# A change to a kernel

A Trainium2 kernel in raw Bass. Each change is traced through the code before it is run; then its result is given, and at the end why.

## The inputs

From the reference program:

~~~python
kernel_name = 'mk_conv_seq_d2_conv_nchw64_r4_22c021'
~~~

The reference program's inputs, by name, type and shape:

~~~text
x: float32 [8, 16, 64, 64]
L0_conv_ln_w: float32 [16]
L0_conv_ln_b: float32 [16]
L0_conv_dw_w: float32 [16, 1, 3, 3]
L0_conv_dw_b: float32 [16]
L0_conv_eca_w1: float32 [1, 1, 3]
L0_conv_eca_w2: float32 [1, 1, 3]
L0_conv_eca_w3: float32 [1, 1, 3]
L0_conv_eca_wc: float32 [1, 3, 3]
L0_conv_wq: float32 [16, 16]
L0_conv_wk: float32 [16, 16]
L0_conv_wv: float32 [16, 16]
L0_conv_down_w: float32 [8, 1, 2, 2]
L0_conv_down_b: float32 [8]
L0_conv_sa_w: float32 [1, 16]
L0_conv_sa_b: float32 [1]
L0_conv_po_w: float32 [16, 16]
L0_conv_po_b: float32 [16]
L1_conv_w_off: float32 [27, 16, 3, 3]
L1_conv_b_off: float32 [27]
L1_conv_w: float32 [16, 16, 3, 3]
L1_conv_b: float32 [16]
L1_conv_gamma: float32 [16]
L1_conv_beta: float32 [16]
~~~

## The kernel

This version passes the check below. Parts that the changes do not touch are left out, as marked.

~~~python
from contextlib import ExitStack
import numpy as np
import concourse.bass as bass
from concourse import mybir
F32 = mybir.dt.float32
BF16 = mybir.dt.bfloat16
ALU = mybir.AluOpType
ACT = mybir.ActivationFunctionType
AX = mybir.AxisListType
B, C, H, W = 8, 16, 64, 64
HW = H * W
P = B * C
WS = 8
NWR = H // WS
CS = C // 2
SCALE = CS ** -0.5
SHIFT = WS // 2
HE = H + SHIFT
K1 = WS * WS
K2 = (WS // 2) ** 2
CH = 512
NCH = HW // CH
RPC = CH // W
KK = 9
OC = 3 * KK
PAIRS = B // 2
BR = 4
NR = 2 * BR + 1
TOP = BR + 1
NBLK = -(-H // NR)
IR = TOP + NBLK * NR
LN_EPS, BN_EPS = 1e-6, 1e-5
FOLD = 27
AHEAD = NCH
_WCOLS = [("wq", C), ("wk", C), ("wv", C), ("po", C), ("sa", 1), ("woff", KK * OC), ("w", KK * C),
          ("ln_w", 1), ("ln_b", 1), ("dw_b", 1), ("po_b", 1), ("dw", KK), ("down", 4), ("down_b", 1),
          ("b", 1), ("gamma", 1), ("beta", 1)]
_RCOLS = [("w1", 3), ("w2", 3), ("w3", 3), ("wc", 9), ("sa_b", 1)]
_CCOLS = [("ident", P), ("eps_ln", 1), ("eps_bn", 1), ("bmask", B), ("bmod", PAIRS), ("h0", B), ("h1", B), ("ec", C), ("wide", 2 * P - B), ("spread", 4 * P), ("bmt", P), ("osum", P),
          ("negx", 1), ("kxadd", 1), ("xg", CH), ("jrel", NR),
          ("jabs", NBLK * NR), ("yabs", H * KK)]
def _columns(spec):
    at, out = 0, {}
    for name, n in spec:
        out[name] = (at, at + n)
        at += n
    return out, at
WCOL, NWC = _columns(_WCOLS)
RCOL, NRC = _columns(_RCOLS)
CCOL, NCC = _columns(_CCOLS)
def constants():
    c = np.zeros((P, NCC), np.float32)
    def put(name, a):
        c[:a.shape[0], CCOL[name][0]:CCOL[name][1]] = a.reshape(a.shape[0], -1)
# ... lines 55 to 71 left out
    put("jrel", np.tile(np.arange(NR) - float(BR), (P, 1)))
    put("jabs", np.tile(np.arange(NBLK * NR) * 1.0, (P, 1)))
    y, k = np.meshgrid(np.arange(H), np.arange(KK), indexing="ij")
    put("yabs", np.tile((y + k // 3 - 1.0).reshape(1, -1), (P, 1)))
# ... lines 76 to 83 left out
def build(nc, x, wpack, rpack, boff, consts, selc, out):
    ctx = ExitStack()
    with ctx:
        def sb(name, shape, dt=F32):
            return ctx.enter_context(nc.sbuf_tensor(name, shape, dt))
        def sem(name):
            return ctx.enter_context(nc.semaphore(name))
        px_dram = nc.dram_tensor("px_scratch", (B, 3, KK, HW), BF16, kind="Internal").ap()
# ... lines 92 to 98 left out
        MEAN, WQ, WK, WV, PO, SA = range(6)
# ... lines 100 to 102 left out
        rs = two[:, 0, CH:CH + HW // C]
        small = sb("small", [P, 64])
        ecab = sb("ecab", [B, 128])
        flag = sb("flag", [1, 1], mybir.dt.int32)
        def cutter(name, n):
            region, at = sb(name, [P, n]), [0]
            def cut(k):
                if k is None:
                    at[0] = 0
                    return None
                at[0] += k
                assert at[0] <= n, (name, at[0], n)
                return region[:, at[0] - k:at[0]]
            return cut
# ... lines 117 to 142 left out
        on = cut2(2 * P).rearrange("p (u k) -> p u k", u=2)
# ... lines 144 to 149 left out
        py = x0t[:, 0:H * PAIRS * KK]
        ab = x0t[:, H * PAIRS * KK:H * PAIRS * KK + 2 * KK * W].rearrange("p (u k) -> p u k", u=2)
        x0 = x0t[:, :]
        PS = ctx.enter_context(nc.psum_tensor("PS", [P, 8, 512], F32))
        def w_(name):
            return wr[:, WCOL[name][0]:WCOL[name][1]]
        def r_(name):
            return rp[:, RCOL[name][0]:RCOL[name][1]]
        def c_(name, parts=P):
            return cst[0:parts, CCOL[name][0]:CCOL[name][1]]
        def grid(flat, c):
            return flat.rearrange("p (r c) -> p r c", c=c)
# ... lines 162 to 170 left out
        def mid(ap, n):
            return ap.unsqueeze(1).to_broadcast([ap.shape[0], n, ap.shape[1]])
        def end(ap, n):
            return ap.unsqueeze(len(ap.shape)).to_broadcast(list(ap.shape) + [n])
        def done(n, per=1):
            return (n + 3) * per
        def free(n, per=1):
            return (n + 1) * per
# ... lines 179 to 201 left out
        px_in, px_ready, row_out, fold_ready = sem("px_in"), sem("px_ready"), sem("row_out"), sem("fold_ready")
        is_ready, im_ready, im_out = sem("is_ready"), sem("im_ready"), sem("im_out")
        ad_ready, aa_ready, ar_ready, aw_ready = sem("ad_ready"), sem("aa_ready"), sem("ar_ready"), sem("aw_ready")
        bc_ready, ab_ready, wt_ready, t_ready = sem("bc_ready"), sem("ab_ready"), sem("wt_ready"), sem("t_ready")
        u_ready, os_ready = sem("u_ready"), sem("os_ready")
        off_max, off_row, off_step, flag_ready = sem("off_max"), sem("off_row"), sem("off_step"), sem("flag_ready")
        abs_ready, part_ready = sem("abs_ready"), sem("part_ready")
        ob_ready, ot2_ready, z_ready, bn_step = sem("ob_ready"), sem("ot2_ready"), sem("z_ready"), sem("bn_step")
        bn_sum, bn_mean, bn_sq, bn_var, bn_std, bn_aff = [sem("bn_" + n) for n in "sum mean sq var std aff".split()]
        f_ready, r_ready, stored = sem("f_ready"), sem("r_ready"), sem("stored")
        def branches(eng, streams, passes):
            eng.wait_ge(flag_ready, 1)
            large = eng.value_load(flag[0:1, 0:1], min_val=0, max_val=1)
            with eng.If(large == 0):
                streams()
                eng.nop()
            with eng.Else():
                with eng.Fori(0, PAIRS) as g:
                    with eng.Fori(0, NBLK) as band:
                        passes(g * NBLK + band, g, band)
                eng.nop()
        def stream(eng, pair):
            def chunks(f):
                f(0, 0)
                with eng.Fori(0, (NCH - 2) // 2) as i:
                    f(2 * i + 1, 1)
                    f(2 * i + 2, 0)
                f(NCH - 1, 1)
            with eng.Fori(0, PAIRS - 1) as g:
                pair(g, False, chunks)
            pair(PAIRS - 1, True, chunks)
        block = ctx.enter_context(nc.Block())
        LAST = 2
# ... lines 235 to 249 left out
                sp.wait_ge(xs_in, 64 * (j + 1))
                sp.sem_inc(xs_ready, 1)
            sp.sem_inc(px_done, 2)
            with sp.Fori(0, NCH // 2) as step:
                i = step * 2
                for u in range(2):
                    n = i + u
                    sp.wait_ge(lo_ready, done(n))
                    for b in range(B):
                        row, h = OC * (b % PAIRS) + KK, b // PAIRS
                        sp.dma_start(px_dram[b, :, :, bass.ds(n * CH, CH)].rearrange("s k c -> k s c"),
                                     spl[row:row + KK, u, :, h * CH:(h + 1) * CH]).then_inc(px_stored[u], 16)
                    sp.wait_ge(px_stored[u], 16 * B * (step + 1))
                    sp.sem_inc(px_done, 1)
            def load_px(count, g, first, n):
                for h in range(2):
                    sp.dma_start(sx[3 * KK * h:3 * KK * (h + 1), bass.ds(first, n)],
                                 px_dram[bass.ds(g + h * PAIRS, 1), :, :, bass.ds(first, n)].rearrange("b s k c -> (b s k) c")).then_inc(px_in, 16)
                sp.wait_ge(px_in, 32 * count + 32)
                sp.sem_inc(px_ready, 1)
            def all_px():
                with sp.Fori(0, NCH) as c:
                    load_px(c, 0, c * CH, CH)
                def next_px(g):
                    with sp.Fori(0, NCH) as c:
                        sp.wait_ge(bc_ready, done(g * H + c * RPC + RPC - 1))
                        load_px((g + 1) * NCH + c, g + 1, c * CH, CH)
                with sp.Fori(0, PAIRS - 1) as g:
                    next_px(g)
            def pass_px(p, g, band):
                sp.wait_ge(bc_ready, p * H + LAST)
                load_px(p, g, 0, HW)
            branches(sp, all_px, pass_px)
            with sp.Fori(0, 4) as n:
                sp.wait_ge(r_ready, n + 1)
                sp.dma_start(out.rearrange("b c h w -> (b c) (h w)")[:, bass.ds(n * 1024, 1024)],
                             z[:, bass.ds(n * 1024, 1024)]).then_inc(stored, 16)
            sp.wait_ge(stored, 64)
        @block.gpsimd
        def _(pool):
            pool.memset(v0, 0.0).then_inc(pads_ready, 1)
            pool.memset(xp[:, :], 0.0).then_inc(pads_ready, 1)
            pool.wait_ge(ln_ready, done(NCH - 1))
            pool.tensor_copy(xe3[:, H:HE, 0:W], xe3[:, 0:SHIFT, 0:W]).then_inc(ext_ready, 1)
            pool.wait_ge(ext_ready, 1)
            pool.tensor_copy(xe3[:, :, W:HE], xe3[:, :, 0:SHIFT]).then_inc(ext_ready, 1)
            pool.sem_inc(staged, 4)
            pool.wait_ge(k_out, done(NCH - 1))
            pool.wait_ge(q_out, done(NCH - 1))
            pool.wait_ge(v_out, done(NCH - 1))
            pool.wait_ge(down_step, 8 * NCH)
            with pool.Fori(0, 32 // 2) as step:
                i = step * 2
                for u in range(2):
                    n = i + u
                    pool.wait_ge(vt_ready, free(n))
                    pool.sem_inc(pool_turn, 1)
                    pool.tensor_tensor(
                        kb[:, u].rearrange("p w (b k) -> p w b k", b=B),
                        kw[:, bass.ds(n * 2 * K1, 2 * K1)].rearrange("p (w k) -> p w k", w=2).unsqueeze(2).to_broadcast([P, 2, B, K1]),
                        mid(c_("h0"), 2).unsqueeze(3).to_broadcast([P, 2, B, K1]), ALU.mult).then_inc(staged, 1)
                    pool.tensor_tensor(
                        kvb[:, u].rearrange("p w t (b k) -> p (w t) b k", b=B),
                        kv[:, bass.ds(n * 4 * K2, 4 * K2)].rearrange("p (w k) -> p w k", w=4).unsqueeze(2).to_broadcast([P, 4, B, K2]),
                        mid(c_("h1"), 4).unsqueeze(3).to_broadcast([P, 4, B, K2]), ALU.mult).then_inc(staged, 1)
            pool.wait_ge(ye_out, done(31))
            pool.tensor_copy(ye3[:, 0:SHIFT, SHIFT:HE], ye3[:, H:HE, SHIFT:HE]).then_inc(yext_ready, 1)
            pool.wait_ge(yext_ready, 1)
            pool.tensor_copy(ye3[:, 0:H, 0:SHIFT], ye3[:, 0:H, W:HE]).then_inc(yext_ready, 1)
            pool.sem_inc(gx_ready, 2)
            with pool.Fori(0, NCH // 2) as step:
                for u in range(2):
                    n = 2 * step + u
                    pool.wait_ge(sg_ready, done(n))
                    pool.sem_inc(pool_turn, 1)
                    pool.tensor_tensor(two[:, u, CH:], two[:, u, CH:], x1[:, bass.ds(n * CH, CH)], ALU.mult).then_inc(gx_ready, 1)
            pool.sem_inc(rest_ready, 2)
            pool.memset(wt, 0.0).then_inc(zeros_ready, 1)
            with pool.Fori(0, NCH // 2) as step:
                i = step * 2
                for u in range(2):
                    n = i + u
                    pool.wait_ge(hi_ready, done(n))
                    pool.wait_ge(lo_ready, n + 2)
                    pool.sem_inc(pool_turn, 1)
                    pool.tensor_tensor(rest, two[0:PAIRS * OC, u, :], spl[0:PAIRS * OC, u, 0, :], ALU.subtract).then_inc(rest_ready, 1)
            pool.wait_ge(om_ready, done(NCH - 1, 2))
            pool.memset(img4[:, 0:TOP], 0.0).then_inc(zeros_ready, 1)
            pool.memset(img4[:, TOP + H:IR], 0.0).then_inc(zeros_ready, 1)
            pool.sem_inc(ad_ready, 2)
            pool.sem_inc(aw_ready, 2)
            pool.sem_inc(fold_ready, 2)
            pool.wait_ge(tr_ready, done(NCH - 1))
            pool.wait_ge(py_out, done(NCH - 1, 2))
            pool.wait_ge(mk_out, done(NCH - 1, 2))
            def stage(g, yc, u, h):
                pool.tensor_tensor(
                    two[:, u, :].rearrange("p (r h c) -> p r h c", h=2, c=W)[:, :, h, :],
                    xp3[:, bass.ds(RPC * yc + 1, RPC), 1:1 + W],
                    c_("bmask")[:, bass.ds(g + h * PAIRS, 1)].unsqueeze(2).to_broadcast([P, RPC, W]),
                    ALU.mult).then_inc(is_ready, 1)
            def difference(g, yc, rows_of_band):
                rows = bass.ds(RPC * yc, RPC)
                pool.tensor_tensor(
                    aw4[:, rows],
                    py4[:, rows, bass.ds(g, 1), :].rearrange("p r g k -> p (r g) k").unsqueeze(3).to_broadcast([P, RPC, KK, NR]),
                    mid(rows_of_band, RPC).unsqueeze(2).to_broadcast([P, RPC, KK, NR]), ALU.subtract).then_inc(ad_ready, 1)
            def modulate(n, g, yc):
                rows = bass.ds(RPC * yc, RPC)
                pool.wait_ge(ar_ready, done(n))
                pool.sem_inc(pool_turn, 1)
                pool.tensor_tensor(
                    aw4[:, rows], aw4[:, rows],
                    mk4[:, rows, bass.ds(g, 1), :].rearrange("p r g k -> p (r g) k").unsqueeze(3).to_broadcast([P, RPC, KK, NR]),
                    ALU.mult).then_inc(aw_ready, 1)
            def tables_ahead():
                pool.wait_ge(zeros_ready, 3)
                difference(0, 0, c_("jrel"))
                modulate(0, 0, 0)
                def pair(g, last, chunks):
                    def chunk(c, u, end=False):
                        s = g * NCH + c
                        for r in range(RPC):
                            pool.wait_ge(u_ready, done(s * RPC + r))
                            pool.sem_inc(pool_turn, 1)
                            pool.tensor_tensor(uu[:, r % 4, FOLD:2 * FOLD, :], uu[:, r % 4, FOLD:2 * FOLD, :],
                                               uu[:, r % 4, 0:FOLD, :], ALU.add).then_inc(fold_ready, 1)
                            if r == 0 and not last:
                                pool.wait_ge(bc_ready, done(s * RPC))
                                pool.sem_inc(pool_turn, 1)
                            if r in (1, 2) and not last:
                                stage(g + 1, c, u, r - 1)
                            nxt = (g + 1, 0) if end else (g, c + 1)
                            if r == 0 and not (last and end):
                                difference(*nxt, c_("jrel"))
                            if r == 6 and not (last and end):
                                modulate(s + 1, *nxt)
                    chunks(lambda c, u: chunk(c, u, isinstance(c, int) and c == NCH - 1))
                stream(pool, pair)
            def tables(p, g, band):
                pool.wait_ge(zeros_ready, 3)
                for yc in range(NCH):
                    pool.wait_ge(im_ready, free(NCH + p * NCH + yc))
                    pool.sem_inc(pool_turn, 1)
                    for h in range(2):
                        stage(g, yc, yc % 2, h)
                pool.wait_ge(abs_ready, 1)
                pool.wait_ge(u_ready, p * H + LAST)
                pool.sem_inc(pool_turn, 1)
                for yc in range(NCH):
                    difference(g, yc, c_("jabs")[:, bass.ds(band * NR, NR)])
                for yc in range(NCH):
                    modulate(p * NCH + yc, g, yc)
            branches(pool, tables_ahead, tables)
        @block.vector
        def _(dve):
            v = nc.vector
            for s, n in ((xc_ready, 2), (xn_ready, 2),
                         (max_ready, 4), (sub_ready, 4), (sum_ready, 4), (rcp_ready, 2), (on_ready, 4),
                         (yc_ready, 2), (tt_ready, 2), (xl_ready, 2), (om_out, 4),
                         (is_ready, 4), (mid_ready, 2), (lo_ready, 2), (u_ready, 2), (os_ready, 2), (ob_ready, 4)):
                dve.sem_inc(s, n)
            dve.wait_ge(w_in, 80)
            bm = c_("bmask")
            v.tensor_scalar(bd[:, MEAN, :].rearrange("p (b c) -> p b c", b=B), end(bm, C), 1.0 / C, None, ALU.mult).then_inc(bd_ready, 1)
            for slot, name in ((WQ, "wq"), (WK, "wk"), (WV, "wv"), (PO, "po")):
                v.tensor_tensor(bd[:, slot, :].rearrange("p (b c) -> p b c", b=B), mid(w_(name), B), end(bm, C), ALU.mult).then_inc(bd_ready, 1)
            v.tensor_scalar(bd[:, SA, :].rearrange("p (b c) -> p b c", b=B), end(bm, C), w_("sa"), None, ALU.mult).then_inc(bd_ready, 1)
            for h in range(2):
                part = slice(64 * h, 64 * (h + 1))
                v.tensor_tensor(
                    woff[part, 0:3].rearrange("p t (b k) -> p t b k", b=PAIRS),
                    w_("woff")[part, 3 * h * OC:3 * (h + 1) * OC].rearrange("p (t k) -> p t k", k=OC).unsqueeze(2).to_broadcast([64, 3, PAIRS, OC]),
                    mid(c_("bmod")[part], 3).unsqueeze(3).to_broadcast([64, 3, PAIRS, OC]), ALU.mult).then_inc(bd_ready, 1)
            v.tensor_tensor(
                woff[:, 3:6].rearrange("p t (b k) -> p t b k", b=PAIRS),
                w_("woff")[:, 6 * OC:9 * OC].rearrange("p (t k) -> p t k", k=OC).unsqueeze(2).to_broadcast([P, 3, PAIRS, OC]),
                mid(c_("bmod"), 3).unsqueeze(3).to_broadcast([P, 3, PAIRS, OC]), ALU.mult).then_inc(bd_ready, 1)
            v.tensor_copy(selb[:, :, :].rearrange("p k m -> p (k m)"), two[0:2 * 3 * KK, :, :].rearrange("p a b -> p (a b)")[:, 0:KK * P]).then_inc(bd_ready, 1)
            v.tensor_scalar(bcol[:, :], bcol[:, :], c_("kxadd", PAIRS * OC), None, ALU.add).then_inc(bd_ready, 1)
            v.memset(ecab[:, :], 0.0).then_inc(bd_ready, 1)
            dve.wait_ge(bd_ready, 12)
            def deviations(n, u):
                rows = bass.ds(n * RPC, RPC)
                dve.wait_ge(mu_ready, done(n))
                v.tensor_tensor(xe3[:, rows, 0:W], x03[:, rows, :], grid(PS[:, u, :], W), ALU.subtract).then_inc(xc_ready, 1)
            def normalise(n, u):
                rows = bass.ds(n * RPC, RPC)
                dve.wait_ge(rb_ready, done(n))
                v.tensor_tensor(xe3[:, rows, 0:W], xe3[:, rows, 0:W], grid(PS[:, u, :], W), ALU.mult).then_inc(xn_ready, 1)
            with dve.Fori(0, NCH // 2) as step:
                for u in range(2):
                    deviations(2 * step + u, u)
            dve.wait_ge(std_ready, 1)
            v.reciprocal(rs, rs).then_inc(rstd_ready, 1)
            dve.wait_ge(sq_ready, done(NCH - 1))
            with dve.Fori(0, NCH // 2) as step:
                for u in range(2):
                    normalise(2 * step + u, u)
            def halve(n):
                dve.wait_ge(v_out, done(n))
                dve.wait_ge(k_out, done(n))
                for tap in range(4):
                    for t, src in enumerate((kw, vw)):
                        o = kv4[:, bass.ds(NWR * n, NWR), t, :].rearrange("p w (r s) -> p w r s", r=4)
                        s4 = src[:, bass.ds(n * CH, CH)].rearrange("p (w r a s b) -> p a b w r s", r=4, a=2, s=4, b=2)[:, tap // 2, tap % 2]
                        if tap == 0:
                            ins = v.tensor_scalar(o, s4, w_("down")[:, 0:1], w_("down_b") if t == 0 else 0.0, ALU.mult, ALU.add)
                        else:
                            dve.wait_ge(down_step, 8 * n + 2 * tap - 1 + t)
                            ins = v.scalar_tensor_tensor(o, s4, w_("down")[:, tap:tap + 1], o, ALU.mult, ALU.add)
                        ins.then_inc(down_step, 1)
            with dve.Fori(0, NCH) as n:
                halve(n)
            def scores(n, u):
                dve.wait_ge(s_ready, done(n))
                s0 = PS[:, u, :].rearrange("p (b k) -> p b k", b=B)
                s1 = PS[:, 2, 0:P].rearrange("p (b k) -> p b k", b=B)
                v.reduce_max(sm[:, u, 0, 0:B], s0, axis=AX.X).then_inc(max_ready, 1)
                v.reduce_max(sm[:, u, 0, B:2 * B], s1, axis=AX.X).then_inc(max_ready, 1)
                dve.wait_ge(pt_ready, free(n))
                dve.wait_ge(max_ready, done(n, 2))
                v.tensor_tensor(ee[:, u, 0:B * K1].rearrange("p (b k) -> p b k", b=B), s0,
                                end(sm[:, u, 0, 0:B], K1), ALU.subtract).then_inc(sub_ready, 1)
                v.tensor_tensor(ee[:, u, B * K1:].rearrange("p (b k) -> p b k", b=B), s1,
                                end(sm[:, u, 0, B:2 * B], K2), ALU.subtract).then_inc(sub_ready, 1)
            def sums(n, u):
                dve.wait_ge(exp_ready, done(n))
                v.reduce_sum(sm[:, u, 1, 0:B], ee[:, u, 0:B * K1].rearrange("p (b k) -> p b k", b=B), axis=AX.X).then_inc(sum_ready, 1)
                v.reduce_sum(sm[:, u, 1, B:2 * B], ee[:, u, B * K1:].rearrange("p (b k) -> p b k", b=B), axis=AX.X).then_inc(sum_ready, 1)
                dve.wait_ge(sum_ready, done(n, 2))
                v.reciprocal(sm[:, u, 2, :], sm[:, u, 1, :]).then_inc(rcp_ready, 1)
                dve.wait_ge(rcp_ready, done(n))
                dve.wait_ge(o_ready, done(n))
                dve.wait_ge(ot_ready, free(n))
                for hd in range(2):
                    v.tensor_tensor(on[:, u, :].rearrange("p (b c) -> p b c", b=B)[:, :, CS * hd:CS * (hd + 1)],
                                    PS[:, 3, hd * P:(hd + 1) * P].rearrange("p (b c) -> p b c", b=B)[:, :, CS * hd:CS * (hd + 1)],
                                    end(sm[:, u, 2, B * hd:B * (hd + 1)], CS), ALU.mult).then_inc(on_ready, 1)
            taps = [(0, 0)] + [(dy, dx) for dy in (-1, 0, 1) for dx in (-1, 0, 1) if (dy, dx) != (0, 0)]
            def conv_taps(which, row, rows, before):
                for t in which:
                    dy, dx = taps[t]
                    wcol = w_("dw")[:, 3 * (dy + 1) + dx + 1:3 * (dy + 1) + dx + 2]
                    if isinstance(row, int) and row == 0 and dy < 0:
                        continue
                    skip = isinstance(row, int) and row + rows == H and dy > 0
                    ca, cb = max(0, -dx), W - max(0, dx)
                    src = xe3[:, bass.ds(row + dy, rows - skip), ca + dx:cb + dx]
                    dst = x13[:, bass.ds(row, rows - skip), ca:cb]
                    if t == 0:
                        ins = v.tensor_scalar(dst, src, wcol, w_("dw_b"), ALU.mult, ALU.add)
                    else:
                        dve.wait_ge(conv_step, before + (t if not (isinstance(row, int) and row == 0 and t > 3) else t - 3))
                        ins = v.scalar_tensor_tensor(dst, src, wcol, dst, ALU.mult, ALU.add)
                    ins.then_inc(conv_step, 1)
            for n in range(4):
                scores(n, n % 2)
                conv_taps(range(3 * n, min(KK, 3 * n + 3)), 0, 1, 0)
                if n >= 1:
                    sums(n - 1, (n - 1) % 2)
            with dve.Fori(1, NWR) as i:
                for jj, which in enumerate((range(0, 3), range(3, 5), range(5, 7), range(7, 9))):
                    scores(4 * i + jj, jj % 2)
                    conv_taps(which, WS * i - WS + 1, WS, KK * i - 3)
                    sums(4 * i + jj - 1, (jj - 1) % 2)
            sums(31, 1)
            conv_taps(range(KK), H - WS + 1, WS - 1, KK * NWR - 3)
            dve.wait_ge(conv_step, KK * (NWR + 1) - 3)
            v.reduce_sum(small[:, 0:1], x1[:, (H - WS + 1) * W:], axis=AX.X).then_inc(eca_step, 1)
            dve.wait_ge(eca_step, 1)
            v.tensor_scalar(small[:, 16:32], c_("ec"), small[:, 0:1], None, ALU.mult).then_inc(eca_step, 1)
            dve.wait_ge(eca_sum, 1)
            v.tensor_scalar(ecab[:, 4:20], PS[0:B, 6, 0:C], 1.0 / HW, None, ALU.mult).then_inc(eca_step, 1)
            dve.wait_ge(eca_step, 3)
            steps = 3
            for t in range(3):
                for j, d in enumerate((1, 2, 4)):
                    zz = ecab[:, 33 + 20 * j:33 + 20 * j + C]
                    src = ecab[:, 4 + (t - 1) * d:4 + (t - 1) * d + C]
                    wc = r_("w%d" % (j + 1))[0:B, t:t + 1]
                    if t == 0:
                        ins = v.tensor_scalar(zz, src, wc, None, ALU.mult)
                    else:
                        dve.wait_ge(eca_step, steps - 2)
                        ins = v.scalar_tensor_tensor(zz, src, wc, zz, ALU.mult, ALU.add)
                    ins.then_inc(eca_step, 1)
                    steps += 1
            for j in range(3):
                for t in range(3):
                    src = ecab[:, 32 + 20 * j + t:32 + 20 * j + t + C]
                    wc = r_("wc")[0:B, 3 * j + t:3 * j + t + 1]
                    acc = ecab[:, 92:92 + C]
                    dve.wait_ge(eca_step, steps)
                    if j == t == 0:
                        ins = v.tensor_scalar(acc, src, wc, None, ALU.mult)
                    else:
                        ins = v.scalar_tensor_tensor(acc, src, wc, acc, ALU.mult, ALU.add)
                    ins.then_inc(eca_step, 1)
                    steps += 1
            dve.wait_ge(eca_step, steps)
            v.tensor_copy(ecab[:, 92:92 + C], ecab[:, 92:92 + C]).then_inc(eca_pre, 1)
            dve.wait_ge(eca_back, 1)
            v.tensor_tensor(small[:, 32:48], PS[:, 6, 32:48], c_("ec"), ALU.mult).then_inc(eca_step, 1)
            dve.wait_ge(eca_step, steps + 1)
            v.reduce_sum(small[:, 1:2], small[:, 32:48], axis=AX.X).then_inc(eca_step, 1)
            dve.wait_ge(eca_step, steps + 2)
            dve.wait_ge(yext_ready, 2)
            def yc_(n, u):
                dve.wait_ge(po_ready, free(n))
                v.tensor_scalar(grid(two[:, u, 0:CH], W), ye3[:, bass.ds(n * RPC, RPC), 0:W],
                                small[:, 1:2], w_("down_b"), ALU.mult, ALU.add).then_inc(yc_ready, 1)
            def mix(n, u):
                dve.wait_ge(gx_ready, done(n))
                v.tensor_tensor(two[:, u, 0:CH], two[:, u, 0:CH], two[:, u, CH:], ALU.add).then_inc(tt_ready, 1)
            def residual(n, u):
                dve.wait_ge(po_ready, done(n))
                v.scalar_tensor_tensor(xp3[:, bass.ds(n * RPC + 1, RPC), 1:1 + W], grid(PS[:, 2 + u, :], W), w_("po_b"),
                                       x03[:, bass.ds(n * RPC, RPC), :], ALU.add, ALU.add).then_inc(xl_ready, 1)
            yc_(0, 0)
            yc_(1, 1)
            mix(0, 0)
            with dve.Fori(0, (NCH - 2) // 2) as step:
                for u in range(2):
                    n = 2 * step + u + 1
                    yc_(n + 1, u)
                    mix(n, 1 - u)
                    residual(n - 1, u)
            mix(NCH - 1, 1)
            residual(NCH - 2, 0)
            residual(NCH - 1, 1)
            with dve.Fori(0, NCH // 2) as step:
                i = step * 2
                for u in range(2):
                    n = i + u
                    dve.wait_ge(om_ready, done(n, 2))
                    dve.wait_ge(tr_ready, free(n))
                    dve.wait_ge(rest_ready, free(n))
                    for h in range(2):
                        v.scalar_tensor_tensor(two[0:PAIRS * OC, u, h * CH:(h + 1) * CH], PS[0:PAIRS * OC, 2 * h + u, :],
                                               bcol[:, :], c_("xg", PAIRS * OC), ALU.add, ALU.add).then_inc(om_out, 1)
                    dve.wait_ge(rest_ready, done(n))
                    v.tensor_copy(spl[0:PAIRS * OC, u, 1, :], rest).then_inc(mid_ready, 1)
                    dve.wait_ge(mid_ready, done(n))
                    v.tensor_tensor(spl[0:PAIRS * OC, u, 2, :], rest, spl[0:PAIRS * OC, u, 1, :], ALU.subtract).then_inc(lo_ready, 1)
            def stage(n, u):
                dve.wait_ge(im_ready, free(n))
                for h in range(2):
                    v.tensor_tensor(
                        two[:, u, :].rearrange("p (r h c) -> p r h c", h=2, c=W)[:, :, h, :],
                        xp3[:, bass.ds(RPC * n + 1, RPC), 1:1 + W],
                        c_("bmask")[:, h * PAIRS:h * PAIRS + 1].unsqueeze(2).to_broadcast([P, RPC, W]),
                        ALU.mult).then_inc(is_ready, 1)
            dve.wait_ge(tr_ready, done(NCH - 1))
            stage(0, 0)
            stage(1, 1)
            dve.wait_ge(py_out, done(NCH - 1, 2))
            v.tensor_reduce(small[:, 10:11], py, AX.X, ALU.max, apply_absolute_value=True).then_inc(off_max, 1)
            stage(2, 0)
            stage(3, 1)
            dve.wait_ge(off_row, 1)
            v.reduce_max(small[0:1, 11:12], PS[0:1, 3, 0:P], axis=AX.X).then_inc(off_step, 1)
            dve.wait_ge(off_step, 1)
            v.tensor_scalar(flag[:, :], small[0:1, 11:12], float(BR), None, ALU.is_gt).then_inc(flag_ready, 1)
            with dve.Fori(2, NCH // 2) as step:
                for u in range(2):
                    stage(2 * step + u, u)
            def products(n, y, u, u4):
                dve.wait_ge(t_ready, done(n))
                v.tensor_tensor(
                    uu[:, u4].rearrange("p (b a) o -> p b a o", b=3), PS[:, 3 * u:3 * u + 3, 0:432].rearrange("p b (a o) -> p b a o", o=C),
                    aw4[:, bass.ds(y, 1), :, :].rearrange("p y (b k) j -> p (y b) (k j)", b=3).unsqueeze(3).to_broadcast([P, 3, 3 * NR, C]),
                    ALU.mult).then_inc(u_ready, 1)
            def total(y, g):
                return os4[:, bass.ds(y, 1), bass.ds(g, 1), :].rearrange("p y g o -> p (y g o)")
            def interpolate_all():
                def pair(g, last, chunks):
                    def add(n, y, u):
                        dve.wait_ge(fold_ready, done(n))
                        v.tensor_reduce(total(y, g), uu[:, u, FOLD:, :].rearrange("p a o -> p o a"), AX.X, ALU.add).then_inc(os_ready, 1)
                    def chunk(c, u):
                        s = g * NCH + c
                        dve.wait_ge(aw_ready, done(s))
                        for r in range(RPC):
                            products(s * RPC + r, c * RPC + r, r % 2, r % 4)
                            if r > 0 or not isinstance(c, int) or c > 0:
                                add(s * RPC + r - 1, c * RPC + r - 1, (r - 1) % 4)
                    chunks(chunk)
                    add(g * H + H - 1, H - 1, 3)
                stream(dve, pair)
            def interpolate(p, g, band):
                with dve.Fori(0, H // RPC) as step:
                    y0 = step * RPC
                    dve.wait_ge(aw_ready, p * NCH + NCH + LAST)
                    for r in range(RPC):
                        u = r % 2
                        y = y0 + r
                        n = p * H + y
                        products(n, y, u, u)
                        dve.wait_ge(u_ready, done(n))
                        dve.wait_ge(os_ready, n + LAST)
                        v.tensor_reduce(small[:, 16:32], uu[:, u].rearrange("p a o -> p o a"), AX.X, ALU.add).then_inc(part_ready, 1)
                        dve.wait_ge(part_ready, n + 1)
                        v.tensor_tensor(total(y, g), total(y, g), small[:, 16:32], ALU.add).then_inc(os_ready, 1)
            dve.wait_ge(flag_ready, 1)
            large = dve.value_load(flag[0:1, 0:1], min_val=0, max_val=1)
            with dve.If(large == 0):
                interpolate_all()
                dve.wait_ge(os_ready, done(PAIRS * H - 1))
            with dve.Else():
                dve.wait_ge(px_done, done(NCH - 1))
                v.memset(osam, 0.0).then_inc(off_step, 1)
                dve.wait_ge(off_step, 2)
                v.tensor_tensor(py4, py4, c_("yabs").rearrange("p (r k) -> p r k", k=KK).unsqueeze(2).to_broadcast([P, H, PAIRS, KK]),
                                ALU.add).then_inc(abs_ready, 1)
                with dve.Fori(0, PAIRS) as g:
                    with dve.Fori(0, NBLK) as band:
                        interpolate(g * NBLK + band, g, band)
                dve.wait_ge(os_ready, done(NBLK * PAIRS * H - 1))
            with dve.Fori(0, NCH // 2) as step:
                i = step * 2
                for u in range(2):
                    n = i + u
                    dve.wait_ge(ot2_ready, free(n))
                    for h in range(2):
                        v.tensor_copy(two[:, u, :].rearrange("p (r h c) -> p r h c", h=2, c=W)[:, :, h, :],
                                      osam[:, bass.ds(n * CH, CH)].rearrange("p (r c) -> p r c", c=W)).then_inc(ob_ready, 1)
            dve.wait_ge(z_ready, done(NCH - 1, 2))
            v.reduce_sum(small[:, 2:3], small[:, 8:16], axis=AX.X).then_inc(bn_sum, 1)
            dve.wait_ge(bn_mean, 1)
            v.tensor_scalar(small[:, 4:5], PS[:, 2, 0:1], -1.0 / (B * HW), None, ALU.mult).then_inc(bn_step, 1)
            dve.wait_ge(bn_std, 1)
            v.reciprocal(small[:, 6:7], small[:, 6:7]).then_inc(bn_step, 1)
            dve.wait_ge(bn_step, 2)
            v.tensor_tensor(small[:, 6:7], small[:, 6:7], w_("gamma"), ALU.mult).then_inc(bn_step, 1)
            dve.wait_ge(bn_step, 3)
            v.scalar_tensor_tensor(small[:, 7:8], small[:, 4:5], small[:, 6:7], w_("beta"), ALU.mult, ALU.add).then_inc(bn_aff, 1)
            with dve.Fori(0, 4) as n:
                dve.wait_ge(f_ready, n + 1)
                zc = z[:, bass.ds(n * 1024, 1024)]
                v.tensor_tensor(grid(zc, W), grid(zc, W), xp3[:, bass.ds(n * 16 + 1, 16), 1:1 + W], ALU.add).then_inc(r_ready, 1)
        @block.scalar
        def _(act):
            a = nc.scalar
            act.dma_start(wr[:, :], wpack).then_inc(w_in, 16)
            act.dma_start(rp[:, :], rpack.to_broadcast([P, NRC])).then_inc(w_in, 16)
            act.dma_start(bcol[:, :], boff).then_inc(w_in, 16)
            for s, n in ((k_out, 2), (q_staged, 4), (ln_ready, 2), (sq_ready, 2), (q_out, 2), (v_out, 2), (exp_ready, 2), (vt_out, 6), (pt_out, 4),
                         (ye_out, 2), (sg_ready, 2), (hi_ready, 2), (row_out, 2), (mk_out, 4), (py_out, 4), (im_out, 6), (ab_ready, 4), (wt_ready, 4), (aa_ready, 2), (ar_ready, 2), (z_ready, 4)):
                act.sem_inc(s, n)
            def squares(n, u):
                act.wait_ge(xc_ready, done(n))
                act.wait_ge(var_ready, free(n))
                act.sem_inc(act_turn, 1)
                a.activation(grid(two[:, u, 0:CH], W), xe3[:, bass.ds(n * RPC, RPC), 0:W], ACT.Square).then_inc(sq_ready, 1)
            def affine(n):
                rows = xe3[:, bass.ds(n * RPC, RPC), 0:W]
                act.wait_ge(xn_ready, done(n))
                act.sem_inc(act_turn, 1)
                a.activation(rows, rows, ACT.Identity, bias=w_("ln_b"), scale=w_("ln_w")).then_inc(ln_ready, 1)
            act.wait_ge(bd_ready, 12)
            squares(0, 0)
            squares(1, 1)
            with act.Fori(1, NCH // 2) as step:
                for u in range(2):
                    squares(2 * step + u, u)
            act.wait_ge(var_ready, done(NCH - 1))
            a.activation(rs, PS[:, 2, 0:HW // C], ACT.Sqrt, bias=c_("eps_ln")).then_inc(std_ready, 1)
            with act.Fori(0, NCH) as n:
                affine(n)
            with act.Fori(0, NCH // 2) as step:
                i = step * 2
                for u in range(2):
                    n = i + u
                    act.wait_ge(qkv_ready, done(n))
                    for dst, bank, s in ((kw, 2 + u, k_out), (vw, 4 + u, v_out), (qw, u, q_out)):
                        a.activation(dst[:, bass.ds(n * CH, CH)].rearrange("p (j r c) -> p r j c", j=NWR, r=WS),
                                     PS[:, bank, :].rearrange("p (r j c) -> p r j c", j=NWR, r=WS), ACT.Copy).then_inc(s, 1)
            def values(n, u):
                act.wait_ge(vt_ready, done(n))
                act.wait_ge(o_ready, free(n))
                for h in range(2):
                    a.activation(v0[64 * h:64 * (h + 1), u, :, :, h, :],
                                 PS[64 * h:64 * (h + 1), 4, 0:256].rearrange("p (w a b c) -> p w a b c", w=2, a=4, b=2)[:, :, :, h, :],
                                 ACT.Copy).then_inc(vt_out, 1)
                a.activation(v1[:, u].rearrange("p w k -> p (w k)"), PS[:, 4, 256:512], ACT.Copy).then_inc(vt_out, 1)
            def exps(n, u):
                act.wait_ge(sub_ready, done(n, 2))
                a.activation(ee[:, u, :], ee[:, u, :], ACT.Exp, scale=SCALE).then_inc(exp_ready, 1)
            def probs(n, u):
                act.wait_ge(pt_ready, done(n))
                act.wait_ge(o_ready, free(n))
                a.activation(pts[:, u, 0:4, :].rearrange("p t k -> p (t k)"), PS[:, 6, :], ACT.Copy).then_inc(pt_out, 1)
                a.activation(pts[:, u, 4, :], PS[:, 7, 0:P], ACT.Copy).then_inc(pt_out, 1)
            def write(n, row, col):
                act.wait_ge(ot_ready, done(n))
                for_rows = ye3[:, bass.ds(row, WS), col:col + 2 * WS] if not isinstance(row, int) else ye3[:, row:row + WS, col:col + 2 * WS]
                a.activation(for_rows.rearrange("p r (w c) -> p w r c", w=2),
                             PS[:, 5, 0:P].rearrange("p (w r c) -> p w r c", w=2, r=WS), ACT.Copy).then_inc(ye_out, 1)
            act.wait_ge(pads_ready, 2)
            def stage(n, u):
                act.wait_ge(vt_ready, free(n))
                act.sem_inc(act_turn, 1)
                a.activation(qs[:, u], qw[:, bass.ds(n * 2 * K1, 2 * K1)].rearrange("p (w k) -> p w k", w=2), ACT.Copy).then_inc(q_staged, 1)
                a.activation(vs[:, u], vw[:, bass.ds(n * 2 * K1, 2 * K1)].rearrange("p (w k) -> p w k", w=2).unsqueeze(2).to_broadcast([P, 2, 2, K1]),
                             ACT.Copy).then_inc(q_staged, 1)
# ... lines 756 to 768 left out
            def four(i, last):
                for jj in range(4):
                    n = 4 * i + jj
                    probs(n - 1, (jj - 1) % 2)
                    values(n, jj % 2)
                    if not last or jj < 3:
                        stage(n + 1, (jj + 1) % 2)
                    exps(n, jj % 2)
                    write(n - 2, WS * i + SHIFT - (WS if jj < 2 else 0), 16 * ((jj - 2) % 4) + SHIFT)
# ... lines 778 to 783 left out
            act.wait_ge(conv_step, KK * NWR - 3)
            a.activation(x1[:, 0:(H - WS + 1) * W], x1[:, 0:(H - WS + 1) * W], ACT.Copy, accum_out=small[:, 3:4]).then_inc(x1_sum, 1)
            act.wait_ge(x1_sum, 1)
            a.activation(small[:, 48:64], c_("ec"), ACT.Copy, scale=small[:, 3:4]).then_inc(x1_sum, 1)
            act.wait_ge(eca_pre, 1)
            a.activation(ecab[:, 108:108 + C], ecab[:, 92:92 + C], ACT.Sigmoid).then_inc(eca_gate, 1)
# ... lines 790 to 811 left out
            def row(n, u, slot=None):
                act.wait_ge(bc_ready, done(n))
                a.activation(ab[:, u, 0:320], PS[:, 6, 0:320], ACT.Abs, bias=c_("negx")).then_inc(ab_ready, 1)
                a.activation(ab[:, u, 320:576], PS[:, 7, 0:256], ACT.Abs, bias=c_("negx")).then_inc(ab_ready, 1)
                act.wait_ge(t_ready, free(n))
                act.wait_ge(ab_ready, done(n, 2))
                for h in range(2):
                    a.activation(wt[W * h:W * (h + 1), u, :, W * h:W * (h + 1)],
                                 ab[W * h:W * (h + 1), u, :].rearrange("p (k c) -> p k c", k=KK), ACT.Relu, bias=1.0, scale=-1.0).then_inc(wt_ready, 1)
                    if slot is None or h == 1:
                        continue
                    a.activation(img4[:, bass.ds(slot, 1)].rearrange("p r k o -> p (r k o)"), PS[:, 7, 256:400], ACT.Copy).then_inc(row_out, 1)
            def image_chunk(n, yc, u):
                act.wait_ge(im_ready, done(n))
                act.sem_inc(act_turn, 1)
                for b, k in enumerate((3, 3, 2)):
                    a.activation(img4[:, bass.ds(RPC * yc + TOP + 3 * b, k)], PS[:, 4 * u + b, 0:144 * k].rearrange("p (r k o) -> p r k o", k=KK, o=C),
                                 ACT.Copy).then_inc(im_out, 1)
            def hat(n, yc, stage):
                rows = aw4[:, bass.ds(RPC * yc, RPC)].rearrange("p r k j -> p (r k j)")
                act.wait_ge((ad_ready, aa_ready)[stage], done(n))
                act.sem_inc(act_turn, 1)
                if stage == 0:
                    a.activation(rows, rows, ACT.Abs).then_inc(aa_ready, 1)
                else:
                    a.activation(rows, rows, ACT.Relu, bias=1.0, scale=-1.0).then_inc(ar_ready, 1)
# ... lines 838 to 840 left out
                def pair(g, last, chunks):
                    def chunk(c, u):
                        s = g * NCH + c
                        first, end = (isinstance(c, int) and c == e for e in (0, NCH - 1))
                        for r in range(RPC):
                            slot = TOP + H - RPC + r if first else None if last else c * RPC + (TOP - RPC + r)
                            row(s * RPC + r, r % 2, slot)
                            if r in (4, 6) and not (last and end):
                                hat(s + 1, 0 if end else c + 1, (r - 4) // 2)
                    chunks(chunk)
                stream(act, pair)
            def weights(p, g, band):
                act.wait_ge(t_ready, p * H + LAST)
                for yc in range(NCH):
                    image_chunk(NCH + p * NCH + yc, yc, yc % 2)
                for stage in range(2):
                    for yc in range(NCH):
                        hat(p * NCH + yc, yc, stage)
                with act.Fori(0, H // RPC) as step:
                    for r in range(RPC):
                        row(p * H + step * RPC + r, r % 2)
# ... lines 862 to 866 left out
            with act.Fori(0, NCH // 2) as step:
                i = step * 2
                for u in range(2):
                    n = i + u
                    act.wait_ge(ot2_ready, done(n))
                    for h in range(2):
                        part = slice(64 * h, 64 * (h + 1))
                        a.activation(z[part, bass.ds(n * CH, CH)].rearrange("p (b r c) -> p b r c", b=2, c=W),
                                     PS[part, 2 * u:2 * u + 2, :].rearrange("p b (r h c) -> p b r h c", h=2, c=W)[:, :, :, h, :],
                                     ACT.Identity, bias=w_("b")[part], accum_out=small[part, bass.ds(n + 8, 1)]).then_inc(z_ready, 1)
            act.wait_ge(z_ready, done(NCH - 1, 2))
            act.wait_ge(bn_step, 1)
            a.activation(aw[:, 0:HW], z, ACT.Square, bias=small[:, 4:5], accum_out=small[:, 5:6]).then_inc(bn_sq, 1)
            act.wait_ge(bn_var, 1)
            a.activation(small[:, 6:7], PS[:, 2, 1:2], ACT.Sqrt, bias=c_("eps_bn"), scale=1.0 / (B * HW)).then_inc(bn_std, 1)
            act.wait_ge(bn_aff, 1)
            with act.Fori(0, 4) as n:
                zc = z[:, bass.ds(n * 1024, 1024)]
                a.activation(zc, zc, ACT.Relu, bias=small[:, 7:8], scale=small[:, 6:7]).then_inc(f_ready, 1)
        @block.tensor
        def _(pe):
            def mm(o, l, r, start=True, stop=True):
                return nc.tensor.matmul(o, l, r, start=start, stop=stop)
            for s, n in ((rb_ready, 2), (mu_ready, 2), (var_ready, 2), (qkv_ready, 2), (s_ready, 2), (vt_ready, 2), (pt_ready, 2), (o_ready, 2),
                         (ot_ready, 2), (gate_ready, 2), (po_ready, 2), (om_ready, 4), (tr_ready, 2), (im_ready, 2), (bc_ready, 2),
                         (t_ready, 2), (ot2_ready, 2)):
                pe.sem_inc(s, n)
            pe.wait_ge(x_in, 16)
            pe.wait_ge(bd_ready, 12)
            def means(n, u):
                pe.wait_ge(xc_ready, free(n))
                mm(PS[:, u, :], bd[:, MEAN, :], x0[:, bass.ds(n * CH, CH)]).then_inc(mu_ready, 1)
            def variances(n, u):
                pe.wait_ge(sq_ready, done(n))
                for q in (2 * n, 2 * n + 1):
                    at = CCOL["wide"][0] + P - B - B * q
                    ins = mm(PS[:, 2, 0:HW // C], cst[:, at:at + P], two[:, u, HW // C * (q % 2):HW // C * (q % 2 + 1)],
                             start=q == 0, stop=q == C - 1)
                ins.then_inc(var_ready, 1)
# ... lines 906 to 932 left out
            def scores(n, u):
                pe.wait_ge(staged, done(n, 2))
                pe.wait_ge(q_staged, done(n, 2))
                pe.wait_ge(sub_ready, 2 * n + 4)
                for w in range(2):
                    mm(PS[64 * w:64 * (w + 1), u, :], qs[:, u, w, :], kb[:, u, w, :])
                    ins = mm(PS[64 * w:64 * (w + 1), 2, 0:P], qs[:, u, w, :], kvb[:, u, w, 0, :])
                ins.then_inc(s_ready, 1)
            def values(n, u):
                pe.wait_ge(vt_out, 3 * n + 6)
                for w in range(2):
                    nc.tensor.transpose(PS[:, 4, w * P:(w + 1) * P], vs[:, u, w].rearrange("p d k -> p (d k)"), ident)
                    ins = nc.tensor.transpose(PS[:, 4, 256 + w * P:256 + (w + 1) * P], kvb[:, u, w, 1, :], ident)
                ins.then_inc(vt_ready, 1)
            def probs(n, u):
                pe.wait_ge(exp_ready, done(n))
                pe.wait_ge(pt_out, 2 * n + 4)
                for t in range(5):
                    ins = nc.tensor.transpose(PS[:, 6, P * t:P * (t + 1)] if t < 4 else PS[:, 7, 0:P], ee[:, u, P * t:P * (t + 1)], ident)
                ins.then_inc(pt_ready, 1)
            def attend(n, u):
                pe.wait_ge(pt_out, done(n, 2))
                pe.wait_ge(vt_out, done(n, 3))
                pe.wait_ge(on_ready, 2 * n + 4)
                for w in range(2):
                    part = slice(64 * w, 64 * (w + 1))
                    for t in range(4):
                        mm(PS[part, 3, 32 * t:32 * (t + 1)], pts[:, u, t, part],
                           v0[:, u, w, t].rearrange("p b c -> p (b c)"))
                    ins = mm(PS[part, 3, P:2 * P], pts[:, u, 4, part], v1[:, u, w, :])
                ins.then_inc(o_ready, 1)
            def back(n, u):
                pe.wait_ge(on_ready, done(n, 2))
                pe.wait_ge(ye_out, n + 2)
                nc.tensor.transpose(PS[:, 5, 0:P], on[:, u, :], ident).then_inc(ot_ready, 1)
# ... lines 968 to 990 left out
            pe.wait_ge(x1_sum, 2)
            mm(PS[0:B, 6, 0:C], c_("bmask"), small[:, 16:32], stop=False)
            mm(PS[0:B, 6, 0:C], c_("bmask"), small[:, 48:64], start=False).then_inc(eca_sum, 1)
            pe.wait_ge(eca_gate, 1)
            pe.wait_ge(eca_step, 3)
            pe.wait_ge(pt_out, done(31, 2))
            mm(PS[:, 6, 32:48], cst[0:B, CCOL["bmt"][0]:CCOL["bmt"][1]], ecab[:, 108:108 + C]).then_inc(eca_back, 1)
            def gate(n, u):
                pe.wait_ge(yc_ready, done(n))
                pe.wait_ge(sg_ready, free(n))
                mm(PS[:, u, :], bd[:, SA, :], two[:, u, 0:CH]).then_inc(gate_ready, 1)
            def project(n, u):
                pe.wait_ge(tt_ready, done(n))
                pe.wait_ge(xl_ready, free(n))
                mm(PS[:, 2 + u, :], bd[:, PO, :], two[:, u, 0:CH]).then_inc(po_ready, 1)
# ... lines 1006 to 1014 left out
            def offsets(n, u):
                pe.wait_ge(om_out, free(n, 2))
                for h in range(2):
                    for t in range(6):
                        rows = 128 if t < 3 else 64
                        ins = mm(PS[0:PAIRS * OC, 2 * h + u, :], woff[0:rows, t, :],
                                 xs[0:rows, h, bass.ds(n * RPC + 2 * (t // 3), RPC), t % 3:t % 3 + W], start=t == 0, stop=t == 5)
                    ins.then_inc(om_ready, 1)
            def to_samples(n, u):
                pe.wait_ge(om_out, done(n, 2))
                pe.wait_ge(py_out, free(n, 2))
                pe.wait_ge(mk_out, free(n, 2))
                for r in range(RPC):
                    for h in range(2):
                        ins = mm(PS[64 * h:64 * (h + 1), 4 + 2 * u + r // 4, (r % 4) * PAIRS * OC:(r % 4 + 1) * PAIRS * OC],
                                 two[0:PAIRS * OC, u, h * CH + r * W:h * CH + (r + 1) * W], ident[0:PAIRS * OC, 0:PAIRS * OC])
                ins.then_inc(tr_ready, 1)
# ... lines 1032 to 1042 left out
            def image_row(bank, at, u, r):
                return mm(PS[:, bank, at:at + KK * C], two[:, u, P * r:P * (r + 1)], w_("w"))
            def image_chunk(n, u):
                pe.wait_ge(is_ready, done(n, 2))
                pe.wait_ge(im_out, free(n, 3))
                for r in range(RPC):
                    ins = image_row(4 * u + r // 3, 144 * (r % 3), u, r)
                ins.then_inc(im_ready, 1)
            def px(n, y, image=None, before=False):
                pe.wait_ge(ab_ready, 2 * n + 4)
                if before:
                    pe.wait_ge(row_out, n + 2)
                if image is not None:
                    image_row(7, 256, *image)
                for k in range(KK):
                    o = PS[:, 6, W * k:W * (k + 1)] if k < 5 else PS[:, 7, W * (k - 5):W * (k - 4)]
                    ins = mm(o, selb[:, k, :], sx[:, bass.ds(y * W, W)])
                ins.then_inc(bc_ready, 1)
            def taps(n, y, u, band):
                pe.wait_ge(wt_ready, done(n, 2))
                pe.wait_ge(u_ready, free(n))
                for k in range(KK):
                    ins = mm(PS[:, 3 * u + k // 3, 144 * (k % 3):144 * (k % 3 + 1)], wt[:, u, k, :],
                             img4[:, bass.ds(y + k // 3 if band is None else band * NR + TOP, NR), k, :])
                ins.then_inc(t_ready, 1)
# ... lines 1068 to 1072 left out
            pe.wait_ge(off_max, 1)
            mm(PS[0:1, 3, 0:P], small[:, 10:11], ident).then_inc(off_row, 1)
            with pe.Fori(1, NCH // 2) as step:
                for u in range(2):
# ... lines 1077 to 1084 left out
                    def chunk(c, u):
                        s = g * NCH + c
                        first, end = (isinstance(c, int) and c == e for e in (0, NCH - 1))
                        here = first or not last
                        for r in range(RPC):
                            n = s * RPC + r
                            if r < RPC - 1:
                                px(n + 1, c * RPC + r + 1, (1 - u, r + 1) if here else None, here)
                            elif not (last and end):
                                pe.wait_ge(px_ready, s + 2)
                                if not last:
                                    pe.wait_ge(is_ready, done(s + AHEAD, 2))
                                px(n + 1, 0 if end else (c + 1) * RPC, (u, 0) if not last else None, here)
                            taps(n, c * RPC + r, r % 2, None)
# ... lines 1099 to 1128 left out
            pe.wait_ge(bn_sum, 1)
            mm(PS[:, 2, 0:1], c_("osum"), small[:, 2:3]).then_inc(bn_mean, 1)
            pe.wait_ge(bn_sq, 1)
            mm(PS[:, 2, 1:2], c_("osum"), small[:, 5:6]).then_inc(bn_var, 1)
def kernel(**inputs):
    import concourse.bacc as bacc
# ... lines 1135 to 1137 left out
    def head1(m):
        return np.concatenate([np.zeros((CS, m.shape[1]), np.float32), m])
# ... lines 1140 to 1149 left out
    arrays = {
        "x": a["x"],
        "wpack": np.tile(np.concatenate([parts[n] for n, _ in _WCOLS], axis=1), (B, 1)),
        "rpack": np.concatenate([rows[n].reshape(1, -1) for n, _ in _RCOLS], axis=1),
        "boff": np.tile(a[L1 + "b_off"][:, None], (PAIRS, 1)),
# ... lines 1155 to 1157 left out
    aps = [nc.dram_tensor("in_" + n, v.shape, F32, kind="ExternalInput").ap() for n, v in arrays.items()]
    o = nc.dram_tensor("out_0", (B, C, H, W), F32, kind="ExternalOutput").ap()
# ... lines 1160 to 1163 left out
~~~

## The check

Each version is built for the chip and then run in the instruction-level simulator with its race detector on. The run must end, and the outputs must be finite and agree with the reference within bounds. A version can fail by a data race, a semaphore race, a deadlock, NaN or inf, wrong values, a read of memory that it has not written, or a refusal by the build. The simulator fills memory that was never written with NaN and refuses most reads of bytes that still belong to an earlier tile.

## Change 1, to the kernel above

~~~diff
--- before.py
+++ after.py
@@ -387,6 +387,7 @@
                     chunks(lambda c, u: chunk(c, u, isinstance(c, int) and c == NCH - 1))
                 stream(pool, pair)
             def tables(p, g, band):
+                pool.wait_ge(im_ready, done(NCH - 1))
                 pool.wait_ge(zeros_ready, 3)
                 for yc in range(NCH):
                     pool.wait_ge(im_ready, free(NCH + p * NCH + yc))
@@ -610,7 +611,7 @@
             dve.wait_ge(off_row, 1)
             v.reduce_max(small[0:1, 11:12], PS[0:1, 3, 0:P], axis=AX.X).then_inc(off_step, 1)
             dve.wait_ge(off_step, 1)
-            v.tensor_scalar(flag[:, :], small[0:1, 11:12], float(BR), None, ALU.is_gt).then_inc(flag_ready, 1)
+            v.tensor_scalar(flag[:, :], small[0:1, 11:12], 1.0, None, ALU.is_gt).then_inc(flag_ready, 1)
             with dve.Fori(2, NCH // 2) as step:
                 for u in range(2):
                     stage(2 * step + u, u)
~~~

### Trace

1. Hunk one puts `pool.wait_ge(im_ready, done(NCH - 1))` at the head of `tables(p, g, band)`. It touches semaphore `im_ready` and the order of the Pool writes to `two`. Hunk two changes the scalar in the `flag` comparison from `float(BR)`=4.0 to 1.0. It touches `flag` [1,1] and the choice between `streams` and `passes`.

2. Operands: 1.0 is an immediate on the same `tensor_scalar`, and its output is still 0 or 1, inside the `value_load` limits. All engines read one flag after `flag_ready` 1, so they agree. If the row-offset maximum is at most 1, the streaming path runs and `tables` is not entered. If it lies in (1, 4], the banded path now runs and must be traced.

3. Can the new wait be met? `done(7)`=10. PE gives `im_ready` 2 credits and one per image chunk. DVE stages chunks 0..7 unconditionally: 0 to 3 explicitly, 4 to 7 in `Fori(2, NCH // 2)`. Eight chunks give 10. None of them needs Pool's banded work, so no cycle forms. For p=1 and for the last pass, p=31, the count is already past 10.

4. What does the wait order? Without it, yc=0 waits `free(8)`=9, which leaves chunk 7 open. Pool's `is_ready` increments could then mix with DVE's, while PE waits `done(7, 2)`=20 for chunk 7. With 10, PE has already passed `is_ready` 20 = 4+16, so every DVE increment has landed. Pool's first pair makes 22, equal to `done(8, 2)`. That mix is closed.

5. Is `two` free? At yc=0, half 0 was last read by chunk 6; at yc=1, `free(9)`=10 covers chunk 7 in half 1. At p=1, yc=0, `free(16)`=17 means chunks 0..14 are complete, and chunk 15 reads half 1. At p=31, yc=7, `free(263)`=264 covers chunk 261, the last user of that half. No overlap.

6. Could Pool overwrite `aw4` or read `py4` early? It waits `abs_ready` 1, behind DVE's `px_done` 10 = 2+8, `off_step` 2 and the in-place add to `py4`. The reduction that read `py4` completed through `off_max`, then `off_row`. For later passes, `u_ready` p*64+2 means all the products of earlier passes finished: 66 at p=1, 1986 at p=31.

7. Weight chain: `ad_ready` starts at 2 and `hat` 0 asks 3; `aa_ready`, `ar_ready` and `aw_ready` follow the same count. DVE asks `aw_ready` p*8+10: 10 at p=0, 258 at p=31, exactly the full eight per pass plus 2.

8. Accumulation: row n waits `u_ready` n+3, then `os_ready` n+2, before overwriting `small[:, 16:32]`, so the previous reader has finished. `part_ready` n+1 guards the scalar-engine-free add that follows. The final wait is `done(2047)`=2050 = 2+2048. The Trainium skill's vector page warns that DRAIN does not secure a same-engine read after write; these waits do. `memset(osam)` is followed by `off_step` 2.

9. Values: `NBLK`=8 bands of 9 rows cover 72 rows, and `IR`=5+72=77. For band 7, taps read slots 68..76; slot 68 is row 63, and `img4[:, TOP + H:IR]` zeros 69..76. `yabs` adds y+k//3-1, and `jabs` subtracts the absolute row, so the hat weights are valid for any offset, small ones included. Negative positions meet no row and give zero.

10. Image rewrite: ACT waits `t_ready` p*64+2 before each pass, so old taps are done. PE's chunk 8 asks `im_out` `free(8, 3)`=27, which chunks 0 to 6 give with 6+21. SP reloads `sx` only after `bc_ready` p*64+2, and `px_in` 32p+32 counts both DMAs of the pass in full, as the DMA page of the Trainium skill requires.

11. PSUM: `taps` uses banks 0..5 with `u_ready` n+1 protecting reuse two rows later; `px` uses 6 and 7 behind `ab_ready` 2n+4. PE's banded loop and its wait before the next pass's image chunks are left out, as are parts of `weights_ahead`; nothing is assumed against them.

12. The change sends moderate offsets through a general path whose printed counts close. The riskiest new access is Pool's first `stage` into `two` with its `is_ready` increment; `pool.wait_ge(im_ready, done(NCH - 1))` closes it. Residual risk lies in unprinted banded PE lines. The forecast is a pass.

Verdict before the run: it passes the check (chance of passing: 83 in 100).

### Result

The version passed the check.

## Why change 1 passed

A near version failed with a semaphore race:

~~~text
SemaphoreRace: Pool (I-1124) increments semaphore 172:is_ready from 20 to 21 and is not ordered after PE (I-11855)'s wait for it >= 20, which can be met by DVE (I-2080) (incremented it to 19), DVE (I-2093) (incremented it to 20) and also by DVE (I-2080) (incremented it to 19) and this update: on hardware the wait may pass after either.
~~~

From that version to this one:

~~~diff
--- before.py
+++ after.py
@@ -388,4 +388,5 @@
                 stream(pool, pair)
             def tables(p, g, band):
+                pool.wait_ge(im_ready, done(NCH - 1))
                 pool.wait_ge(zeros_ready, 3)
                 for yc in range(NCH):
~~~

The easiest place to break is the handover of `is_ready` from DVE to Pool. `is_ready` starts at 4 and DVE adds two for each of eight chunks, so it ends at 20. PE's `image_chunk` for chunk 7 waits `done(7, 2)` = 20. Pool's `stage` in `tables` increments the same semaphore, and its own guard at p=0, yc=0 is `free(8)` = 9. That is 2+7 chunks, so PE may not yet have passed its wait for chunk 7. The other Pool waits ahead of it do not concern that wait.

The near version lacks only `pool.wait_ge(im_ready, done(NCH - 1))`. Its message says Pool's step from 20 to 21 is not ordered after PE's wait for >= 20, which DVE's two increments, or one of them plus Pool's, can meet. With the line, Pool waits for 10 = 2+8. PE increments `im_ready` for chunk 7 only after it passed that wait, so the value 20 belongs to DVE alone. The rule comes from the message; the counts come from the code.

The threshold 1.0 matters because it can send the run into `passes`. The near message, tied to a line in `tables`, shows that path ran. With threshold 4.0 the passing kernel likely streamed instead, where Pool's `stage` sits behind `bc_ready`.

The trace in hindsight. Step 4 decided it: it counted 9 against 10 and named the mixed `is_ready` increments, which the near version's message confirms. Recounted against the code, the counts of step 4 hold, but the last sentence of step 9 is false as written: the weight is Relu(1 - |position - row|), so a position between -1 and 0 still meets row 0 with weight 1 + position, and only positions at or below -1 meet no row. That is what zero padding asks, so the verdict is not touched. Step 2 left open which path runs; the near message shows that the banded path did, at threshold 1.0. The pass settles, for the simulator and this input, the doubt of step 11 about the left-out banded PE lines. It says nothing of the left-out streaming lines of the scalar engine, which step 11 calls `weights_ahead`, because that branch did not run. Banded behaviour on a chip is not run.

To carry over. When a change makes a run take another branch, check whether that branch hands a semaphore's increments from one engine to another, and that the new incrementer is ordered after the last wait meant for the old one, or after the increments which that wait counts, not merely after its buffer half is free.
